# A change to a kernel

A Trainium2 kernel in Tile for eight cores. Each change is traced through the code before it is run; then its result is given, and at the end why.

## The inputs

From the reference program:

~~~python
kernel_name = 'mk_macaron_d1_jaxref_r4_3b79d4'
~~~

The reference program's inputs, by name, type and shape, before any split over the cores:

~~~text
L0_attn_x: bfloat16 [4, 1024, 256]
L0_attn_ln_g: bfloat16 [256]
L0_attn_ln_b: bfloat16 [256]
L0_attn_w_qkvb: bfloat16 [256, 1024]
L0_attn_b_qkvb: bfloat16 [1024]
L0_attn_w_out: bfloat16 [256, 256]
L0_attn_b_out: bfloat16 [256]
L0_ffn_w1_w: bfloat16 [1024, 256]
L0_ffn_w1_s: bfloat16 [1024]
L0_ffn_w2_w: bfloat16 [1024, 256]
L0_ffn_w2_s: bfloat16 [1024]
L0_ffn_h1_w: bfloat16 [1024, 1024]
L0_ffn_h1_s: bfloat16 [1024]
L0_ffn_h2_w: bfloat16 [1024, 1024]
L0_ffn_h2_s: bfloat16 [1024]
L0_ffn_w3_w: bfloat16 [256, 1024]
L0_ffn_w3_s: bfloat16 [256]
~~~

## The kernel

This version passes the check below. Parts that the changes do not touch are left out, as marked.

~~~python
import numpy as np
import concourse.bass as bass
import concourse.tile as tile
from concourse import mybir
from concourse.libnrt import (
    PhysicalAddress,
    get_dma_mask_from_physical,
    logical_to_physical_core_id,
)
from concourse.kernels.custom_comms.operand import DstId, remote_transfer
A = mybir.AluOpType
AF = mybir.ActivationFunctionType
F32 = mybir.dt.float32
BF = mybir.dt.bfloat16
POOL = mybir.EngineType.Pool
AX = mybir.AxisListType.X
T, HID, DH = 1024, 256, 1024
C = 16
H = C // 2
NB = T // C
# ... lines 21 to 27 stand in the diff
    every = ("core_a", "core_b", "hbm")
    spec = {"L0_attn_x": (("core_a", "core_b"), None, None), "L0_ffn_w3_w": (None, every)}
    for nm in ("w1", "w2", "h1", "h2"):
        spec[f"L0_ffn_{nm}_w"] = (every, None)
        spec[f"L0_ffn_{nm}_s"] = (every,)
    return spec
def _pick(ps, pd, n, taken, last=False):
    free = get_dma_mask_from_physical(ps, pd) & ~taken
# ... lines 36 to 39 left out
HOP = {("DVE", "DVE"): 130, ("DVE", "PE"): 180, ("DVE", "ACT"): 150, ("DVE", "POOL"): 160, ("PE", "PE"): 200,
       ("PE", "ACT"): 200, ("PE", "DVE"): 200, ("ACT", "PE"): 165, ("ACT", "DVE"): 145, ("ACT", "ACT"): 145,
       ("ACT", "POOL"): 150, ("POOL", "DVE"): 75, ("POOL", "PE"): 120, ("POOL", "ACT"): 90, ("POOL", "POOL"): 60}
# ... lines 43 to 46 left out
MENG = lambda c, m: "POOL" if c and m < 4 else "DVE"
# ... lines 48 to 65 left out
class Op:
    __slots__ = ("i", "eng", "dur", "fn", "deps", "outs", "need", "lat", "pr", "crit", "bufs", "first", "ready", "start", "end", "loose", "tol", "stg")
class Plan:
    def __init__(self):
        self.ops, self.writers, self.pr, self.crit, self.tol, self.tried = [], {}, 0, False, TOLP, []
    def __call__(self, eng, dur, fn, r=(), w=(), lat=0, after=()):
        o = Op()
        o.i, o.eng, o.dur, o.fn, o.lat, o.pr, o.crit = len(self.ops), eng, dur, fn, lat, self.pr, self.crit
# ... lines 74 to 76 left out
        for k in tuple(r) + tuple(after):
            for d in (self.writers.get(k, ()) if not isinstance(k, Op) else (k,)):
                if d.i not in seen:
                    seen.add(d.i)
                    o.deps.append(d)
                    d.outs.append(o)
        for k in w:
            if isinstance(k, Buf) and k not in self.writers:
# ... lines 85 to 137 left out
    def run(self):
# ... lines 139 to 162 left out
        while done < n:
            best = None
            memo.clear()
            for strict in (True, False):
                for e in engs:
# ... lines 168 to 194 left out
                    t0 = min(t for t, _ in ok)
# ... lines 196 to 243 left out
        return sorted(order, key=lambda o: (o.start, o.i))
# ... lines 245 to 249 left out
def dve(n, mode=1):
    return (66 + n / mode) / 0.96
def act(n, bias=False):
    return (62 + n) / 1.2 + (93 if bias else 0)
def pool(n):
    return 100 + 2 * n
def pe(n, k=1):
    return k * max(25, n * 0.515)
def kernel(tc, ins, outs):
    nc = tc.nc
    V, S_, G, PE, SP = nc.vector, nc.scalar, nc.gpsimd, nc.tensor, nc.sync
    x_d, out_d = ins["L0_attn_x"], outs[0]
# ... lines 262 to 273 left out
    with ExitStack() as es:
        es.enter_context(nc.allow_low_precision(reason="sums are taken in fp32, only the results are bf16"))
        cst = es.enter_context(tc.tile_pool(name="cst", bufs=1))
        psc = es.enter_context(tc.tile_pool(name="psc", bufs=1, space=bass.MemoryType.PSUM))
        P = Plan()
        def t_(name, shape, dt=BF):
            return cst.tile(shape, dt, name=name)
        rings = {}
        def buf(name, n, shape, dt=BF):
            if name not in rings:
                rings[name] = Ring([t_(f"{name}_{i}", shape, dt) for i in range(n)])
            return rings[name].new()
        bankF = Ring([psc.tile([128, 512], F32, name=f"bankF{i}") for i in range(2)])
        bankP = Ring([psc.tile([128, 512], F32, name=f"bankP{i}") for i in range(2)])
        bankA = Ring([[psc.tile([128, 4, H, 16], F32, name="bankA0"), psc.tile([128, H, H, 8], F32, name="bankA1")]])
        S_bank = psc.tile([128, 512], F32, name="S_bank")
        S_ps, spare = S_bank[:, 0:128], S_bank[:, 128:448]
        P.dummy = lambda k: PE.matmul(spare[:, 0:k], lhsT=zero[:, 0:128], rhs=zero[:, 0:k], start=False, stop=True, skip_group_check=True)
        cps = psc.tile([128, 512], F32, name="cps")
        ut_ps = cps[:, 0:128]
        W12 = t_("W12", [128, 8, 4, 128])
# ... lines 295 to 301 stand in the diff
            n = int(np.prod(shape[1:]))
            v = b()[:].bitcast(BF)[:, 0:n]
            return v
        vec = t_("vec", [128, 128])
        vech = t_("vech", [128, 128])
        vec2 = t_("vec2", [128, 128])
        cf = t_("cf", [128, 272], F32)
        ident, onesb, caus = t_("ident", [128, 128]), t_("onesb", [128, 128]), t_("caus", [128, 16])
        mhalf = t_("mhalf", [128, 1], F32)
        warm = t_("warm", [128, 1], F32)
        zero = t_("zero", [128, 512])
        row0 = t_("row0", [128, 128])
        xin = t_("xin", [128, NS, HID])
        wq_raw = t_("wq_raw", [128, 2, 4, 128])
        wout = t_("wout", [128, 2, HID])
        bout = t_("bout", [128, HID])
        raw = {"w1": t_("raw_w1", [128, 256]), "w2": t_("raw_w2", [128, 256]), "h1": t_("raw_h1", [128, 1024]),
               "h2": t_("raw_h2", [128, 1024]), "w3": t_("raw_w3", [128, 2, 128])}
        Tw = Ring([t_(f"Tw{i}", [128, H, H, 24]) for i in range(4)])
        def dma(eng, out, src, key, after=(), dur=560, kb=0.5):
            o = P(eng, dur, lambda: (SP if eng == "SP" else S_).dma_start(out=out, in_=src), r=after, lat=650)
            P("BC", 10 + kb * 2.85, lambda: None, r=[o], w=[key], lat=1900)
        V.memset(vec[:], 0.0)
        V.memset(vech[:], 0.0)
        P.pr = -1
        P("DVE", 75, lambda: V.memset(vec2[:], 0.0), w=["vec20"])
        P("DVE", 75, lambda: V.memset(mhalf[:], -0.5), w=["mhalf"])
        P("DVE", 140, lambda: V.memset(zero[:], 0.0), w=["zero"])
        P("DVE", 600, lambda: V.memset(S_bank[:], 0.0), r=["zero"], w=["S0"])
        P("DVE", 75, lambda: V.memset(row0[:], 1.0), w=["row0"])
        srow = lambda nm: ins[f"L0_ffn_{nm}_s"].rearrange("(r c) -> r c", c=128)
        pid = SP.partition_id()
        par = pid % 2
        dma("SP", vec[0:1, :], srow("w1"), "vec")
        dma("ACT", vec[1:2, :], srow("w2"), "vec")
        dma("SP", cf[:], const_d[:, :], "cf", kb=136)
        dma("ACT", vech[0:1, :], srow("h1"), "vech")
# ... lines 339 to 345 stand in the diff
        dma("SP", raw["h2"][:], ins["L0_ffn_h2_w"][:, :], "raw_h2", kb=256)
        dma("SP", raw["w3"][:], ins["L0_ffn_w3_w"].rearrange("(o p) i -> p o i", p=128), "raw_w3", kb=128)
        dma("SP", vec2[0:2, :], ins["L0_attn_ln_g"].rearrange("(r c) -> r c", c=128), "vec2", after=["vec20"])
        dma("SP", vec2[2:4, :], ins["L0_attn_ln_b"].rearrange("(r c) -> r c", c=128), "vec2", after=["vec20"])
        dma("SP", vec2[4:8, :], ins["L0_attn_b_qkvb"].rearrange("(s c) -> s c", c=256)[:, bass.ds(par * 128, 128)],
            "vec2", after=["vec20"], dur=600)
        for kt in range(2):
# ... lines 353 to 359 stand in the diff
        P("DVE", 135, lambda: V.tensor_copy(onesb[:], cf[:, 128:256]), r=["cf"], w=["onesb"])
        P("DVE", 75, lambda: V.tensor_copy(caus[:], cf[:, 256:272]), r=["cf"], w=["caus"])
        def clear(t, k, dur):
            P("DVE", dur, lambda: V.memset(t[:], 0.0), w=[k])
        P.pr = -1
        col = t_("col", [128, 8], F32)
        col2 = t_("col2", [128, 8], F32)
        def columns(src, dst, k, bank):
            b = bank.new()
            P("PE", 60, lambda: PE.transpose(bf_ps(b, [128, 128]), src[:], ident[:]), r=[k, "ident"], w=[b])
            P("DVE", 80, lambda: V.tensor_copy(dst[:], bf_ps(b, [128, 8])), r=[b], w=[k + "c"])
        columns(vec, col, "vec", bankF)
        colh = t_("colh", [128, 8], F32)
        mine = {"12": t_("m12", [128, 4, 128]), "h1": t_("mh1", [128, 8, 128]), "h2": t_("mh2", [128, 8, 128]),
                "3": t_("m3", [128, 2, 128])}
        def prep(nm, src_of, ci, extra, dst, halves, mk, bank, col=col, ck="vecc", more=()):
            dgs = []
            for o, c_ in enumerate(ci):
                d = t_(f"dg_{nm}{o}", [128, 128])
                P("DVE", 165, lambda d=d, c_=c_: V.tensor_scalar(d[:], ident[:], col[:, c_:c_ + 1], float(extra), A.mult, A.mult),
                  r=[ck, "ident"], w=["dg_" + nm])
                dgs.append(d)
            for lo, hi, eng in halves:
                b = bank.new()
                n = hi - lo
                def mm(b=b, lo=lo, hi=hi):
                    for j in range(lo, hi):
                        src, k = src_of(j)
                        PE.matmul(b()[:, (j - lo) * 128:(j - lo + 1) * 128], lhsT=src, rhs=dgs[k][:], start=True, stop=True)
                P("PE", 60 * n, mm, r=["raw_" + nm, "dg_" + nm], w=[b])
                ev = lambda b=b, lo=lo, hi=hi, n=n, eng=eng: (S_.copy if eng == "ACT" else V.tensor_copy)(
                    dst(lo, hi), b()[:, 0:n * 128])
                mk = mk if isinstance(mk, tuple) else (mk,)
                P(eng, act(n * 128) if eng == "ACT" else dve(n * 128), ev, r=[b, *more], w=list(mk) + [mk[0] + str(lo)])
# ... lines 394 to 398 left out
        prep("h1", lambda j: (raw["h1"][:, j * 128:(j + 1) * 128], 0), [0], 1.0, lambda a, b: fl(mine["h1"], a, b),
             [(0, 4, "ACT"), (4, 8, "DVE")], "mh1", bankP, colh, "vechc")
        prep("h2", lambda j: (raw["h2"][:, j * 128:(j + 1) * 128], 0), [1], 1.0, lambda a, b: fl(mine["h2"], a, b),
             [(0, 4, "ACT"), (4, 8, "DVE")], "mh2", bankP, colh, "vechc")
        P.pr = 99
        for q in range(NS):
            for z in range(0, 2048, 512):
                P("DVE", 200, lambda q=q, z=z: V.tensor_scalar(gat[q][:].rearrange("p a b -> p (a b)")[:, z:z + 512], zero[:], 1.0, None, A.mult),
                  r=["mh2", "zero"], w=["gat0"])
        P.pr = -1
        prep("w3", lambda j: (raw["w3"][:, j, :], j), [2, 3], 0.5, lambda a, b: fl(m3, a, b), [(0, 2, "DVE")], "m3", bankP, colh, "vechc", ["gat0"])
        P.pr = 4
        wq = t_("wq", [128, 2, 4, 128])
        lnb = t_("lnb", [128, 2])
        bias, biash = t_("bias", [128, 4], F32), t_("biash", [128, 1], F32)
        kbias = t_("kbias", [128, 128])
        columns(vec2, col2, "vec2", bankP)
        for kt in range(2):
            P("DVE", 330, lambda kt=kt: V.tensor_scalar(wq[:, kt], wq_raw[:, kt], col2[:, kt:kt + 1], None, A.mult),
              r=["vec2c", "wq_raw"], w=["wq"])
        P("DVE", 70, lambda: V.tensor_copy(lnb[:], col2[:, 2:4]), r=["vec2c"], w=["lnb"])
        bb_ = bankP.new()
        def bmm():
            for sg in range(4):
                for kt in range(2):
                    PE.matmul(bb_()[:, sg:sg + 1], lhsT=wq_raw[:, kt, sg, :], rhs=lnb[:, kt:kt + 1], start=kt == 0, stop=kt == 1)
        P("PE", 400, bmm, r=["lnb", "wq_raw"], w=[bb_])
        P("DVE", 75, lambda: V.tensor_tensor(bias[:], bb_()[:, 0:4], col2[:, 4:8], A.add), r=[bb_, "vec2c"], w=["bias"])
        P("DVE", 165, lambda: V.tensor_scalar(kbias[:], ident[:], bias[:, 1:2], None, A.mult), r=["bias", "ident"], w=["kbias"])
        P("DVE", 70, lambda: V.tensor_scalar(biash[:], bias[:, 3:4], 0.5, None, A.mult), r=["bias"], w=["biash"])
        qT, kT, vT = t_("qT", [128, T]), t_("kT", [128, T]), t_("vT", [128, T])
        Gc = t_("Gc", [128, NB, C])
        x1b = [t_(f"x1b{q}", [128, HID], F32) for q in range(NS)]
        oTs = [t_(f"oTs{q}", [128, 2, NT]) for q in range(NS)]
# ... lines 433 to 439 stand in the diff
            f2d = lambda t: t.rearrange("p a b -> p (a b)")
            sends = [(W12[:].rearrange("p r a b -> p r (a b)"), f2d(m12[:]), W12[:], "m12", "W12", 2920)]
            for wt, m_, k in ((WH1, mine["h1"], "h1"), (WH2, mine["h2"], "h2")):
                for z in (0, 4):
                    sends.append((wt[:, :, z:z + 4].rearrange("p r a b -> p r (a b)"), f2d(m_[:, z:z + 4]), wt[:, :, z:z + 4],
                                  f"m{k}{z}", f"W{k}{z}", 2920))
            sends.append((W3[:], f2d(m3[:]), W3[:], "m3", "W3", 1460))
            for i, (d_, s_, dst, mk, k, dur) in enumerate(sends):
                P("POOL", 120, lambda d_=d_, s_=s_, i=i: cc.remote_dma_broadcast_einops(
                    d_, s_, remote_sem=cc.sems[3 * NS + i], repeat="R p f -> S p R f"), r=[mk] + prev, w=["send" + k], lat=300)
                P("BC", dur, lambda: None, r=["send" + k], w=["in" + k], lat=1500)
                prev = ["send" + k]
            for i, (d_, s_, dst, mk, k, dur) in enumerate(sends):
                P("POOL", 60, lambda i=i, dst=dst: cc.wait_inc(cc.sems[3 * NS + i], 16, acquire=[dst]), r=["in" + k], w=[k])
            P.pr = 99
            for t in Tw.tiles:
                for z in range(0, H, 2):
                    P("DVE", 200, lambda t=t, z=z: V.tensor_scalar(t[:, z:z + 2].rearrange("p j m b -> p (j m b)"), zero[:, 0:384], 1.0, None, A.mult),
                      r=["Wh20", "zero"], w=["Tw0"])
            def pair_send(sem, srcs, dst):
                for arm in tc.SwitchCoreId([POOL], n=128):
                    lg = arm.logical
                    me = lg & 1
                    tr, taken = [], 0
                    for d in (0, 1):
                        pd = logical_to_physical_core_id(lg - me + d, arm.node_id_4, trn_type="TRN2")
                        m = _pick(arm.pa.phys, pd, 8, taken)
                        taken |= m
                        pa = PhysicalAddress.from_phys(pd)
# ... lines 469 to 537 stand in the diff
                        for o in range(4):
                            for k0 in (0, 2, 4, 6):
                                mm(a, hf, o, k0, False)
                        fin(a, hf)
                    if split:
                        bs = [bankF.new(), bankF.new()]
                        for a in bs:
                            P("PE", pe(512), lambda a=a: PE.matmul(a()[:], lhsT=zero[:, 0:128], rhs=zero[:], start=True, stop=True, skip_group_check=True),
                              r=["zero"], w=[a])
                        for hf in range(2):
                            for o in range(4):
                                for k0 in (0, 2):
                                    mm(bs[hf], hf, o, k0, True)
                        for hf in range(2):
                            for o in range(4):
                                for k0 in (4, 6):
                                    mm(bs[hf], hf, o, k0, True)
                            fin(bs[hf], hf)
                        return h2
# ... lines 557 to 569 stand in the diff
                return y
            def stage_f1(q):
                xt = lambda: xin[:, q, :]
                y = ffn(xt, [("x", q)], q == 0, q == 0)
                x1 = buf("x1", 2, [128, HID], F32)
                P("DVE", dve(256), lambda: V.tensor_tensor(x1()[:], y()[:, 0:HID], xt(), A.add), r=[y, ("x", q)], w=[x1])
                mv = stats(lambda: x1()[:], [x1])
                r1 = rsq("a", lambda: mv()[:, 1:2], [mv])
                v2, rr = buf("v2", 2, [128, 1], F32), buf("rr", 2, [128, 1], F32)
                P("DVE", 70, lambda: V.tensor_scalar(v2()[:], mv()[:, 1:2], r1()[:], r1()[:], A.mult, A.mult), r=[mv, r1], w=[v2])
                r2 = rsq("b", lambda: v2()[:], [v2])
                P("DVE", 70, lambda: V.tensor_tensor(rr()[:], r1()[:], r2()[:], A.mult), r=[r1, r2], w=[rr])
# ... lines 582 to 588 stand in the diff
                P("POOL", pool(256), lambda: G.tensor_tensor(yy()[:], yy()[:], x1()[:], A.add), r=[yy, x1], w=[yy])
                P("POOL", pool(256), lambda: G.tensor_tensor(x1b[q][:], yy()[:], bout[:], A.add), r=[yy, "bout"], w=[("x1b", q)])
            def acc_at(j):
                p = j if j >= H // 2 else H - j
                return p - H // 2, 0 if j >= H // 2 else p
            kms, kxs, tws, ats = {}, {}, {}, {}
            def stage_p(c):
                q, h, first = c // 2, c % 2, c == 0
                cs = slice(c * CH, (c + 1) * CH)
                tw = tws[c] = Tw.new()
                km = kms[c] = buf("km", 4, [128, 8, 8, C])
                kx = kxs[c] = buf("kx", 4, [128, 8, 128])
                at = ats[c] = buf("at", 4, [128, 8, CH])
                kp = bankP.new()
# ... lines 603 to 609 stand in the diff
                P("ACT", act(128, 1), lambda: S_.activation(ksq()[:], kp()[:, 0:128], AF.Square), r=[kp], w=[ksq])
                P("DVE", dve(128), lambda: V.tensor_reduce(ssq()[:], ksq()[:].rearrange("p (h d) -> p h d", d=16), AX, A.add), r=[ksq], w=[ssq])
                P("DVE", 75, lambda: V.tensor_scalar(ss2()[:], ssq()[:], 1e-12, None, A.max), r=[ssq], w=[ss2])
                P("POOL", 1620, lambda: G.tensor_tensor(rn()[:], ss2()[:], mhalf[:].to_broadcast([128, 8]), A.pow), r=[ss2, "mhalf"], w=[rn])
                P("DVE", dve(128), lambda: V.tensor_tensor(ktok()[:].rearrange("p (h d) -> p h d", d=16),
                                                           kp()[:, 0:128].rearrange("p (h d) -> p h d", d=16), bc(rn()[:], 2, 16), A.mult),
                  r=[kp, rn], w=[ktok])
                pj = bankP.new()
# ... lines 618 to 624 stand in the diff
                tb, nb = buf("tb", 2, [128, CH], F32), buf("nb", 2, [128, H, 16])
                P("ACT", act(128, 1), lambda: S_.activation(tb()[:], pj()[:, 0:128], AF.Tanh, bias=biash[:], scale=0.5), r=[pj, "biash"], w=[tb])
                for h_ in range(2):
                    P("DVE", dve(64), lambda h_=h_: V.tensor_scalar(nb()[:, :, 8 - 8 * h_:16 - 8 * h_], tb()[:].rearrange("p (b h a) -> p h a b", a=H, h=2)[:, h_], -0.5, -0.5, A.mult, A.add), r=[tb], w=[nb])
                P("ACT", act(128, 1), lambda: S_.activation(vT[:, cs], pj()[:, 128:256], AF.Identity, bias=bias[:, 2:3]), r=[pj, "bias"], w=[("vT", c)])
                P("ACT", act(128, 1), lambda: S_.activation(qT[:, cs], pj()[:, 256:384], AF.Identity, bias=bias[:, 0:1]), r=[pj, "bias"], w=[("qT", c)])
                tp = bankP.new()
                P("PE", pe(128), lambda: PE.transpose(bf_ps(tp, [128, 128]), ktok()[:], ident[:]), r=[ktok], w=[tp])
                kA = buf("kA", 2, [128, H, 16])
                for h_ in range(2):
                    P("DVE", dve(64), lambda h_=h_: V.tensor_copy(kA()[:, :, 8 - 8 * h_:16 - 8 * h_], bf_ps(tp, [128, 128]).rearrange("p (b h a) -> p h a b", a=H, h=2)[:, h_]), r=[tp], w=[kA])
                P("ACT", act(128), lambda: S_.copy(kT[:, cs], bf_ps(tp, [128, 128])), r=[tp], w=[("kT", c)])
                gp, Gb = buf("gp", 2, [128, 28, 16]), buf("Gb", 3, [128, H, H, 16])
                gq, G21 = buf("gq", 2, [128, H, H, 8]), buf("G21", 3, [128, H, H, 8])
                eg, ge = ("DVE", V) if first else ("POOL", G)
                el = lambda n: dve(n, 2) if first else pool(n)
                pieces, off = [], 0
                for w in (4, 2, 1):
                    kk = lambda w=w: kA()[:].rearrange("p (g s w) b -> p g s w b", s=2, w=w)
                    for gi in range(4 // w if w > 1 else 1):
                        n = w * w if w > 1 else 4
                        if w > 1:
                            f = lambda o=off, n=n, w=w, gi=gi, kk=kk: ge.tensor_tensor(
                                gp()[:, o:o + n, :].rearrange("p (j m) b -> p j m b", m=w), bc(kk()[:, gi, 1], 2, w), bc(kk()[:, gi, 0], 1, w), A.mult)
                        else:
                            f = lambda o=off, n=n, kk=kk: ge.tensor_tensor(gp()[:, o:o + n, :], kk()[:, :, 1, 0], kk()[:, :, 0, 0], A.mult)
# ... lines 651 to 653 left out
                ps = bankP.new()
                P("PE", pe(448), lambda: PE.matmul(ps()[:, 0:448], lhsT=onesb[:], rhs=gp()[:].rearrange("p n b -> p (n b)"), start=True, stop=True),
                  r=[gp, "onesb"], w=[ps])
                for w, gi, o, n in pieces:
                    def f(w=w, gi=gi, o=o, n=n):
                        pv = ps()[:, o * 16:(o + n) * 16]
                        nn = nb()[:].rearrange("p (g s w) b -> p g s w b", s=2, w=w)
                        if w == 1:
                            V.tensor_tensor(Gb()[:].rearrange("p j m b -> p (j m) b")[:, H::2 * H + 2, :], pv.rearrange("p (n b) -> p n b", b=16), nn[:, :, 1, 0], A.mult)
                        else:
                            j0 = gi * 2 * w + w
                            V.tensor_tensor(Gb()[:, j0:j0 + w, j0 - w:j0, :], pv.rearrange("p (j m b) -> p j m b", m=w, b=16), bc(nn[:, gi, 1], 2, w), A.mult)
                    P("DVE", dve(n * 16), f, r=[ps, nb], w=[Gb])
                kv = lambda h_: kA()[:, :, 8 - 8 * h_:16 - 8 * h_]
                P(eg, el(512), lambda: ge.tensor_tensor(gq()[:], bc(kv(1), 2, H), bc(kv(0), 1, H), A.mult), r=[kA], w=[gq])
# ... lines 669 to 671 left out
                P("ACT", act(512), lambda: S_.copy(G21()[:].rearrange("p j m b -> p (j m b)"), p2()[:]), r=[p2], w=[G21])
                P("DVE", 135, lambda: V.tensor_copy(tw()[:].rearrange("p j m b -> p (j m) b")[:, ::H + 1, 8:24], nb()[:]), r=[nb, "Tw0"], w=[tw])
                acc = bankA.new()
                for i in range(2):
                    P("PE", pe(512), lambda i=i: PE.matmul(acc()[i][:].rearrange("p j m b -> p (j m b)"), lhsT=ident[:], rhs=zero[:], start=True,
                                                           stop=True, skip_group_check=True), r=["ident", "zero"], w=[acc])
# ... lines 678 to 689 left out
                        P(eM, dve(64 * (m + 1), 2) if eM == "DVE" else pool(64 * (m + 1)), lambda: (V if eM == "DVE" else G).tensor_tensor(
                            pw(), bc(G21()[:, :, m, :], 2, m + 1), bc(tw()[:, m, 0:m + 1, 16:24], 1, H), A.mult),
                            r=[G21, tw] + ([rk[m]] if m else []), w=[pm])
# ... lines 693 to 701 left out
                            P(e2, dve(nz, 2) if e2 == "DVE" else pool(nz), lambda z=z, e2=e2, pzv=pzv: (V if e2 == "DVE" else G).tensor_tensor(
                                pzv(), bc(tw()[:, z:, z, 8:16], 2, H), bc(Mt()[:, z], 1, H - z), A.mult), r=[Mt, tw] + [rk[k_] for k_ in range(1, H)], w=[pz])
# ... lines 704 to 716 left out
                        P("DVE", dve((hi - lo) * (m + 1) * 16, 2), lambda lo=lo, hi=hi: V.tensor_tensor(
                            pv()[:, lo:hi], bc(Gb()[:, m + 1 + lo:m + 1 + hi, m, :], 2, m + 1), bc(tw()[:, m, 0:m + 1, 8:24], 1, hi - lo), A.mult),
                            r=[Gb, tw] + ([rk[m]] if m else []), w=[pr, k_])
# ... lines 720 to 741 left out
                    P("POOL", pool(512), lambda z=z: G.tensor_tensor(
                        km()[:, z:z + 4], bc(kT[:, cs].rearrange("p (b a) -> p b a", a=C)[:, z:z + 4], 2, 8), bc(ones8(), 1, 4), A.mult),
                        r=[("kT", c), "onesb"], w=[km, ("km", c, z)])
# ... lines 745 to 747 left out
                    P("PE", pe(128), lambda i=i: PE.transpose(bf_ps(xp, [128, 1024])[:, i * 128:(i + 1) * 128], blk(i), ident[:]), r=[km, ("km", c, i // 4 * 4)], w=[xp])
# ... lines 749 to 755 left out
                    def f(i=i, n=n):
                        k_ = kms[c - 1]()[:, 7].rearrange("p h a -> p (h a)") if i == 0 else blk(i - 1)
                        PE.matmul(gps()[:, i * C:(i + 1) * C], lhsT=k_, rhs=kT[:, n * C:(n + 1) * C], start=True, stop=True)
# ... lines 759 to 774 left out
            def chain(n):
                c, i = n // 8, n % 8
                ts = slice(n * C, (n + 1) * C)
                tw, kx = tws[c], kxs[c]
                w = cps[:, 128 + (n % 4) * C:128 + (n % 4 + 1) * C]
                after = [("ut", n - 1)] if n else []
                P("PE", pe(C), lambda: PE.matmul(w, lhsT=ident[:], rhs=vT[:, ts], start=True, stop=n == 0), r=[("vT", c)] + after, w=[("w0", n)])
                if n >= 2:
                    s2 = sn[n - 2]
                    P("PE", pe(C), lambda: PE.matmul(w, lhsT=s2()[:], rhs=kT[:, ts], start=False, stop=False), r=[s2, ("kT", c), ("w0", n)], w=[("w1", n)])
                if n >= 1:
                    u1 = us[n - 1]
                    P("PE", pe(C), lambda: PE.matmul(w, lhsT=u1()[:], rhs=Gc[:, n, :], start=False, stop=True),
                      r=[u1, ("Gc", c), ("w0", n), ("w1", n)], w=[("w", n)])
                wk_ = ("w", n) if n else ("w0", n)
                pt = buf("pt", 2, [128, C, C])
                if n < NB - 1:
                    u = buf("u", 3, [128, C])
                else:
                    u = buf("u", 3, [128, C])
                tdep = [wk_, tw] + [("Trow", c, m) for m in range(1, H)]
                P("DVE", dve(128), lambda: V.tensor_tensor(pt()[:, H:].rearrange("p j (g m) -> p g j m", g=2), tw()[:, :, :, i:16:8].rearrange("p j m g -> p g j m"),
                                                           bc(w.rearrange("p (g m) -> p g m", g=2), 2, H), A.mult), r=tdep + [("T21", c)], w=[pt, ("pt", n, 8)])
                P("DVE", dve(64), lambda: V.tensor_tensor(pt()[:, 0:H, 0:H], tw()[:, :, :, 16 + i], bc(w[:, 0:H], 1, H), A.mult), r=tdep, w=[pt, ("pt", n, 0)])
                for lo, hi in ((8, 16), (0, 8)):
                    P("DVE", dve(8 * hi), lambda lo=lo, hi=hi: V.tensor_reduce(u()[:, lo:lo + 8], pt()[:, lo:lo + 8, 0:hi], AX, A.add),
                      r=[pt, ("pt", n, lo)], w=[u])
                ue = buf("ue", 2, [128, 8, C])
                us[n] = buf("us", 18, [128, 128])
                P("DVE", 135, lambda: V.tensor_tensor(ue()[:], bc(u()[:], 1, 8), ones8(), A.mult), r=[u, "onesb"], w=[ue])
                P("PE", pe(128), lambda: PE.matmul(ut_ps, lhsT=ue()[:].rearrange("p h a -> p (h a)"), rhs=ident[:], start=True, stop=True),
                  r=[ue, wk_], w=[("ut", n)])
                v = us[n]
                P("ACT", act(128), lambda: S_.copy(v()[:], ut_ps), r=[("ut", n)], w=[v])
# ... lines 809 to 815 left out
                sn[n] = buf("snc", 3, [128, 128]) if i == 7 else buf("sn", 4, [128, 128])
# ... lines 817 to 819 left out
                P("ACT", act(128), lambda: S_.copy(e()[:], S_ps), r=[("S", n)], w=[e, ("sev", n)])
                P.pr = nxt
                P.crit = True
            def chunk_out(c):
                cs = slice(c * CH, (c + 1) * CH)
                q = c // 2
                at, op = ats[c], bankP.new(jump=True)
                vs = [us[c * 8 + i] for i in range(8)]
                def f():
                    if c > 0:
                        PE.matmul(op()[:, 0:128], lhsT=snc[c]()[:], rhs=qT[:, cs], start=True, stop=True, skip_group_check=True)
                    for i in range(8):
# ... lines 832 to 858 stand in the diff
                        pd = logical_to_physical_core_id(lg - me, arm.node_id_4, trn_type="TRN2")
# ... lines 860 to 883 stand in the diff
                for o in order:
                    n0 = len(nc.cur_bb.bb.instructions)
                    o.fn()
                    l = [x.name for x in nc.cur_bb.bb.instructions[n0:] if str(x.engine).split('.')[-1] != 'Unassigned']
                    print("PLAN", o.i, o.eng, round(o.start), round(o.dur), getattr(o,'stg','d'), o.crit, o.fn.__qualname__.replace('kernel.<locals>.','').replace('<locals>.',''), ','.join(l))
~~~

## The check

Each version is built for the chip and then run in the instruction-level simulator with its race detector on. The run must end, and the outputs must be finite and agree with the reference within bounds. A version can fail by a data race, a semaphore race, a deadlock, NaN or inf, wrong values, a read of memory that it has not written, or a refusal by the build. The simulator fills memory that was never written with NaN and refuses most reads of bytes that still belong to an earlier tile. Tile gives a tile its slot at its first write; tiles of one tag take their slots in the order in which the code first writes them, while other ready work may be reordered; a deadlock over slots is found when the kernel is built.

## Change 1, to the kernel above

~~~diff
--- before.py
+++ after.py
@@ -21,7 +21,7 @@
 L = 256
 NS = T // L
 NT = L // 2
-NBS = L // C
+HT = NT // 2
 CH = 128
 LN_EPS = 1e-5
 def input_shard_spec():
@@ -295,7 +295,7 @@
         WH1 = t_("WH1", [128, 8, 8, 128])
         WH2 = t_("WH2", [128, 8, 8, 128])
         W3 = t_("W3", [128, 8, 256])
-        zr = [t_(f"zr{q}", [128, 2, 2, NT]) for q in range(NS)]
+        zr = [t_(f"zr{q}", [128, 2, 2, 2, HT]) for q in range(NS)]
         orr = [t_(f"orr{q}", [128, 2, NT]) for q in range(NS)]
         gat = [t_(f"gat{q}", [128, 8, HID]) for q in range(NS)]
         def bf_ps(b, shape):
@@ -339,7 +339,10 @@
         for nm in ("w1", "w2"):
             dma("SP", raw[nm][:], ins[f"L0_ffn_{nm}_w"][:, :], "raw_" + nm, kb=64)
         dma("ACT", raw["h1"][:], ins["L0_ffn_h1_w"][:, :], "raw_h1", kb=256)
-        dma("SP", xin[:, 0, :], x_d[0, bass.ds(par * NT, NT), :], ("x", 0), dur=1500, kb=64)
+        def xload(q, dur):
+            for u in range(2):
+                dma("SP", xin[u * HT:(u + 1) * HT, q, :], x_d[0, bass.ds(par * HT + (q * 2 + u) * CH, HT), :], ("x", q), dur=dur if u == 0 else 560, kb=32)
+        xload(0, 1500)
         dma("ACT", vech[1:2, :], srow("h2"), "vech")
         dma("ACT", vech[2:4, :], srow("w3"), "vech")
         P("ACT", 1400, lambda: S_.activation(warm[:], mhalf[:], AF.Gelu), r=["mhalf"], w=["warm"])
@@ -353,7 +356,7 @@
             dma("SP", wq_raw[:, kt], ins["L0_attn_w_qkvb"][kt * 128:(kt + 1) * 128, :]
                 .rearrange("p (s c) -> p s c", c=256)[:, :, bass.ds(par * 128, 128)], "wq_raw", dur=660, kb=256)
         for q in range(1, NS):
-            dma("SP", xin[:, q, :], x_d[0, bass.ds(par * NT + q * L, NT), :], ("x", q), dur=600, kb=64)
+            xload(q, 600)
         dma("SP", wout[:], ins["L0_attn_w_out"].rearrange("(k p) o -> p k o", p=128), "wout", kb=140)
         dma("SP", bout[:], ins["L0_attn_b_out"][:].partition_broadcast(128), "bout", kb=64)
         P("DVE", 135, lambda: V.tensor_copy(ident[:], cf[:, 0:128]), r=["cf"], w=["ident"])
@@ -433,7 +436,7 @@
         u_last = t_("u_last", [128, C])
         ones8 = lambda: onesb[:].rearrange("p (h a) -> p h a", a=C)
         with tc.collective(replica_groups=[list(range(8))],
-                           shared_outs=[t[:] for t in [W12, WH1, WH2, W3] + zr + orr + gat], sems=3 * NS + 6) as cc:
+                           shared_outs=[t[:] for t in [W12, WH1, WH2, W3] + zr + orr + gat], sems=3 * NS + 8) as cc:
             P.pr = -1
             P("POOL", 900, lambda: None, lat=4200, w=["entered"])
             prev = ["entered"]
@@ -469,69 +472,77 @@
                         tr.append(remote_transfer(dst_ids=[DstId(rid=pa.rid, pnc=pa.pnc)], dma_engine_mask=m,
                                                   remote_sem=sem.sem, src=srcs(d), dst=dst(me)))
                     cc.remote_dma_fused(tr)
-            def stats(xt, key):
+            ALL, kept = slice(0, NT), {}
+            def stats(xt, key, ts=ALL):
                 st, mv = buf("st", 2, [128, 6], F32), buf("mv", 3, [128, 2], F32)
-                P("DVE", 335, lambda: V.bn_stats(st()[:], xt()), r=key, w=[st])
-                P("DVE", 80, lambda: V.bn_aggr(mv()[:], st()[:]), r=[st], w=[mv])
+                P("DVE", 335, lambda: V.bn_stats(st()[ts], xt()), r=key, w=[st])
+                P("DVE", 80, lambda: V.bn_aggr(mv()[ts], st()[ts]), r=[st], w=[mv])
                 return mv
-            def rsq(nm, v, key):
+            def rsq(nm, v, key, ts=ALL):
                 e, o = buf(nm + "e", 2, [128, 1], F32), buf(nm + "o", 3, [128, 1], F32)
-                P("DVE", 70, lambda: V.tensor_scalar(e()[:], v(), LN_EPS, None, A.add), r=key, w=[e])
-                P("POOL", 505, lambda: G.tensor_tensor(o()[:], e()[:], mhalf[:, 0:1], A.pow), r=[e, "mhalf"], w=[o])
+                P("DVE", 70, lambda: V.tensor_scalar(e()[ts], v(), LN_EPS, None, A.add), r=key, w=[e])
+                P("POOL", 505, lambda: G.tensor_tensor(o()[ts], e()[ts], mhalf[ts, 0:1], A.pow), r=[e, "mhalf"], w=[o])
                 return o
-            def transp(n, nm):
+            def transp(n, nm, ts=ALL):
+                N, ms = ts.stop - ts.start, slice(0, ts.stop)
                 b, nT = bankP.new(jump=True), buf(nm, 2, [128, 2, 128])
                 def f():
                     for kt in range(2):
-                        PE.transpose(bf_ps(b, [128, 256])[:, kt * 128:(kt + 1) * 128], n()[:, kt * 128:(kt + 1) * 128], ident[:])
+                        PE.transpose(bf_ps(b, [128, 256])[:, kt * 128:kt * 128 + ts.stop], n()[ms, kt * 128:(kt + 1) * 128], ident[ms, ms])
                 P("PE", pe(128, 2), f, r=[n, "ident"], w=[b])
-                P("ACT", act(256), lambda: S_.copy(nT()[:].rearrange("p a b -> p (a b)"), bf_ps(b, [128, 256])), r=[b], w=[nT])
+                P("ACT", act(2 * N), lambda: S_.copy(nT()[:, :, 0:N], bf_ps(b, [128, 256]).rearrange("p (a b) -> p a b", a=2)[:, :, ts]), r=[b], w=[nT])
                 return nT
-            def ffn(xt, key, fast, split=False):
-                mv = stats(xt, key)
-                rs = rsq("f", lambda: mv()[:, 1:2], [mv])
-                n = buf("n", 2, [128, HID])
-                P("DVE", 256, lambda: V.tensor_scalar(n()[:], xt(), mv()[:, 0:1], rs()[:], A.subtract, A.mult),
+            def ffn(xt, key, fast, split=False, ts=ALL):
+                N = ts.stop - ts.start
+                mv = stats(xt, key, ts)
+                rs = rsq("f", lambda: mv()[ts, 1:2], [mv], ts)
+                if N == NT:
+                    n, hl = buf("n", 2, [128, HID]), buf("H2T", 2, [128, 8, 128])
+                else:
+                    if not kept:
+                        kept.update(n=buf("n3", 1, [128, HID]), hl=buf("H2T3", 1, [128, 8, 128]))
+                    n, hl = kept["n"], kept["hl"]
+                P("DVE", 256, lambda: V.tensor_scalar(n()[ts], xt(), mv()[ts, 0:1], rs()[ts], A.subtract, A.mult),
                   r=list(key) + [mv, rs], w=[n])
-                nT = transp(n, "nT")
+                nT = transp(n, "nT", ts)
                 h0 = buf("h1T", 2, [128, 8, 128])
                 def glu(hf):
                     a, b = bankF.new(), (bankP.new(jump=True) if GLUP else bankF.new())
                     def mm(dst, w0, o):
                         def f():
                             for kt in range(2):
-                                PE.matmul(dst()[:, o * 128:(o + 1) * 128], lhsT=W12[:, hf * 4 + o, w0 + kt, :],
-                                          rhs=nT()[:, kt, :], start=kt == 0, stop=kt == 1)
-                        P("PE", pe(128, 2), f, r=[nT, "W12"], w=[dst])
+                                PE.matmul(dst()[:, o * N:(o + 1) * N], lhsT=W12[:, hf * 4 + o, w0 + kt, :],
+                                          rhs=nT()[:, kt, 0:N], start=kt == 0, stop=kt == 1)
+                        P("PE", pe(N, 2), f, r=[nT, "W12"], w=[dst])
                     for o in range(4):
                         mm(a, 0, o)
                     for o in range(4):
                         mm(b, 2, o)
                     th, bs_, tm = buf("th", 2, [128, 512], F32), buf("bs", 2, [128, 512]), buf("tm", 2, [128, 512])
-                    P("ACT", act(512), lambda: S_.activation(th()[:], a()[:], AF.Tanh, scale=0.5), r=[a], w=[th])
-                    P("ACT", act(512), lambda: S_.copy(bs_()[:], b()[:]), r=[b], w=[bs_])
+                    P("ACT", act(4 * N), lambda: S_.activation(th()[:, 0:4 * N], a()[:, 0:4 * N], AF.Tanh, scale=0.5), r=[a], w=[th])
+                    P("ACT", act(4 * N), lambda: S_.copy(bs_()[:, 0:4 * N], b()[:, 0:4 * N]), r=[b], w=[bs_])
                     for z in range(2):
-                        sl = slice(z * 256, z * 256 + 256)
-                        P("DVE", dve(256), lambda sl=sl: V.scalar_tensor_tensor(tm()[:, sl], th()[:, sl], 1.0, a()[:, sl], A.add, A.mult),
+                        sl = slice(z * 2 * N, (z + 1) * 2 * N)
+                        P("DVE", dve(2 * N), lambda sl=sl: V.scalar_tensor_tensor(tm()[:, sl], th()[:, sl], 1.0, a()[:, sl], A.add, A.mult),
                           r=[th, a], w=[tm])
-                    hv = lambda: h0()[:, hf * 4:hf * 4 + 4, :].rearrange("p a b -> p (a b)")
+                    hv = lambda: h0()[:, hf * 4:hf * 4 + 4, 0:N]
+                    v4 = lambda t: t()[:, 0:4 * N].rearrange("p (a b) -> p a b", a=4)
                     if fast:
-                        P("DVE", dve(512, 2), lambda: V.tensor_tensor(hv(), tm()[:], bs_()[:], A.mult), r=[tm, bs_], w=[h0])
+                        P("DVE", dve(4 * N, 2), lambda: V.tensor_tensor(hv(), v4(tm), v4(bs_), A.mult), r=[tm, bs_], w=[h0])
                     else:
-                        P("POOL", pool(512), lambda: G.tensor_tensor(hv(), tm()[:], bs_()[:], A.mult), r=[tm, bs_], w=[h0])
+                        P("POOL", pool(4 * N), lambda: G.tensor_tensor(hv(), v4(tm), v4(bs_), A.mult), r=[tm, bs_], w=[h0])
                 glu(0)
                 glu(1)
-                def layer(nm, wt, h):
-                    h2 = buf(nm + "T", 2, [128, 8, 128])
+                def layer(nm, wt, h, h2, t0):
                     key = "Wh1" if nm == "H1" else "Wh2"
                     def mm(a, hf, o, k0, z):
                         def f():
                             for kt in range(k0, k0 + 2):
-                                PE.matmul(a()[:, o * 128:(o + 1) * 128], lhsT=wt[:, hf * 4 + o, kt, :], rhs=h()[:, kt, :],
+                                PE.matmul(a()[:, o * N:(o + 1) * N], lhsT=wt[:, hf * 4 + o, kt, :], rhs=h()[:, kt, 0:N],
                                           start=kt == 0 and not z, stop=kt == 7 or z, skip_group_check=z)
-                        P("PE", pe(128, 2), f, r=[h, key + str(k0 // 4 * 4)], w=[a])
+                        P("PE", pe(N, 2), f, r=[h, key + str(k0 // 4 * 4)], w=[a])
                     def fin(a, hf):
-                        P("ACT", act(512), lambda: S_.activation(h2()[:, hf * 4:hf * 4 + 4, :].rearrange("p a b -> p (a b)"), a()[:], AF.Gelu),
+                        P("ACT", act(4 * N), lambda: S_.activation(h2()[:, hf * 4:hf * 4 + 4, t0:t0 + N], a()[:, 0:4 * N].rearrange("p (a b) -> p a b", a=4), AF.Gelu),
                           r=[a], w=[h2])
                     def half(hf):
                         a = bankF.new()
@@ -557,13 +568,13 @@
                     half(0)
                     half(1)
                     return h2
-                h1 = layer("H1", WH1, h0)
-                h = layer("H2", WH2, h1)
+                h1 = layer("H1", WH1, h0, buf("H1T", 2, [128, 8, 128]), 0)
+                h = layer("H2", WH2, h1, hl, ts.start)
                 y = bankF.new()
                 def mm3(k0):
                     def f():
                         for kt in range(k0, k0 + 2):
-                            PE.matmul(y()[:, 0:HID], lhsT=h()[:, kt, :], rhs=W3[:, kt, :], start=kt == 0, stop=kt == 7)
+                            PE.matmul(y()[0:ts.stop, 0:HID], lhsT=h()[:, kt, 0:ts.stop], rhs=W3[:, kt, :], start=kt == 0, stop=kt == 7)
                     P("PE", pe(256, 2), f, r=[h, "W3"], w=[y])
                 for k0 in range(0, 8, 2):
                     mm3(k0)
@@ -582,7 +593,7 @@
                 z = buf("z", 2, [128, HID])
                 P("DVE", 330, lambda: V.tensor_scalar(z()[:], x1()[:], mv()[:, 0:1], rr()[:], A.subtract, A.mult), r=[x1, mv, rr], w=[z])
                 zT = transp(z, "zT")
-                P("POOL", 400, lambda: pair_send(cc.sems[q], lambda d: zT()[:], lambda me: zr[q][:, me]), r=[zT], w=[("zs", q)], lat=2300)
+                P("POOL", 400, lambda: pair_send(cc.sems[q], lambda d: zT()[:].rearrange("p k (u t) -> p k u t", u=2), lambda me: zr[q][:, :, :, me, :]), r=[zT], w=[("zs", q)], lat=2300)
                 P("POOL", 60, lambda: cc.wait_inc(cc.sems[q], 16, acquire=[zr[q][:]]), r=[("zs", q)], w=[("zr", q)])
                 yy = buf("yy", 2, [128, HID], F32)
                 P("POOL", pool(256), lambda: G.tensor_scalar(yy()[:], x1()[:], mv()[:, 0:1], r1()[:], A.subtract, A.mult), r=[x1, mv, r1], w=[yy])
@@ -603,7 +614,7 @@
                 def mk():
                     PE.matmul(kp()[:, 0:128], lhsT=row0[:], rhs=kbias[:], start=True, stop=False)
                     for kt in range(2):
-                        PE.matmul(kp()[:, 0:128], lhsT=zr[q][:, h, kt, :], rhs=wq[:, kt, 1, :], start=False, stop=kt == 1)
+                        PE.matmul(kp()[:, 0:128], lhsT=zr[q][:, kt, h].rearrange("p s t -> p (s t)"), rhs=wq[:, kt, 1, :], start=False, stop=kt == 1)
                 P("PE", pe(128, 3), mk, r=[("zr", q), "wq", "kbias", "row0"], w=[kp])
                 ksq, ssq, ss2, rn = buf("ksq", 2, [128, 128], F32), buf("ssq", 2, [128, 8], F32), buf("ss2", 2, [128, 8], F32), buf("rn", 2, [128, 8], F32)
                 ktok = buf("ktok", 2, [128, 128])
@@ -618,7 +629,7 @@
                 def mp(i, sg):
                     def f():
                         for kt in range(2):
-                            PE.matmul(pj()[:, i * 128:(i + 1) * 128], lhsT=wq[:, kt, sg, :], rhs=zr[q][:, h, kt, :], start=kt == 0, stop=kt == 1)
+                            PE.matmul(pj()[:, i * 128:(i + 1) * 128], lhsT=wq[:, kt, sg, :], rhs=zr[q][:, kt, h].rearrange("p s t -> p (s t)"), start=kt == 0, stop=kt == 1)
                     P("PE", pe(128, 2), f, r=[("zr", q), "wq"], w=[pj])
                 for i, sg in enumerate((3, 2, 0)):
                     mp(i, sg)
@@ -832,27 +843,33 @@
                         PE.matmul(op()[:, i * C:128], lhsT=vs[i]()[:], rhs=at()[:, i, i * C:], start=c == 0 and i == 0,
                                   stop=True, skip_group_check=True)
                 P("PE", pe(128) * 6, f, r=vs + [at, ("at", c), ("qT", c)] + ([snc[c]] if c else []), w=[op])
-                P("ACT", act(128), lambda: S_.activation(oTs[q][:, c % 2, :], op()[:, 0:128], AF.Copy, scale=-1.0), r=[op], w=[("oT", q)])
+                P("ACT", act(128), lambda: S_.activation(oTs[q][:, :, c % 2 * HT:(c % 2 + 1) * HT], op()[:, 0:128].rearrange("p (d t) -> p d t", d=2), AF.Copy, scale=-1.0),
+                  r=[op], w=[("oT", q, c % 2 if q == NS - 1 else 2)])
             def stage_c(c):
                 P.crit = True
                 for n in range(c * 8, c * 8 + 8):
                     chain(n)
                 P.crit = False
-            def stage_x(q):
-                P("POOL", 400, lambda: pair_send(cc.sems[NS + q], lambda d: oTs[q][:, d, :], lambda me: orr[q][:, me, :]), r=[("oT", q)], w=[("os", q)], lat=2300)
-                P("POOL", 60, lambda: cc.wait_inc(cc.sems[NS + q], 16, acquire=[orr[q][:]]), r=[("os", q)], w=[("or", q)])
-            def stage_f2(q):
+            def part(q, u):
+                return slice(0, NT) if u == 2 else slice(u * HT, (u + 1) * HT)
+            def stage_x(q, u=2):
+                sem, ts = cc.sems[3 * NS + 6 if u == 1 else NS + q], part(q, u)
+                P("POOL", 400, lambda: pair_send(sem, lambda d: oTs[q][:, d, ts], lambda me: orr[q][:, me, ts]), r=[("oT", q, u)], w=[("os", q, u)], lat=2300)
+                P("POOL", 60, lambda: cc.wait_inc(sem, 16, acquire=[orr[q][:, :, ts]]), r=[("os", q, u)], w=[("or", q, u)])
+            def stage_f2(q, u=2):
+                ts = part(q, u)
+                ms = slice(0, ts.stop)
                 ps = bankP.new(jump=True)
                 def f():
                     for sg in range(2):
-                        PE.matmul(ps()[:, 0:HID], lhsT=orr[q][:, sg, :], rhs=wout[:, sg, :], start=sg == 0, stop=sg == 1)
-                P("PE", pe(256, 2), f, r=[("or", q), "wout"], w=[ps])
+                        PE.matmul(ps()[ms, 0:HID], lhsT=orr[q][:, sg, ms], rhs=wout[:, sg, :], start=sg == 0, stop=sg == 1)
+                P("PE", pe(256, 2), f, r=[("or", q, u), "wout"], w=[ps])
                 x2, xo = buf("x2", 2, [128, HID], F32), buf("xo", 2, [128, HID])
-                P("DVE", dve(256), lambda: V.tensor_tensor(x2()[:], ps()[:, 0:HID], x1b[q][:], A.add), r=[ps, ("x1b", q)], w=[x2])
-                y = ffn(lambda: x2()[:], [x2], q == NS - 1)
-                P("DVE", dve(256), lambda: V.tensor_tensor(xo()[:], y()[:, 0:HID], x2()[:], A.add), r=[y, x2], w=[xo])
+                P("DVE", dve(256), lambda: V.tensor_tensor(x2()[ts], ps()[ts, 0:HID], x1b[q][ts], A.add), r=[ps, ("x1b", q)], w=[x2])
+                y = ffn(lambda: x2()[ts], [x2], q == NS - 1, ts=ts)
+                P("DVE", dve(256), lambda: V.tensor_tensor(xo()[ts], y()[ts, 0:HID], x2()[ts], A.add), r=[y, x2], w=[xo])
                 def send():
-                    sem = cc.sems[2 * NS + q]
+                    sem = cc.sems[3 * NS + 7 if u == 1 else 2 * NS + q]
                     for arm in tc.SwitchCoreId([POOL], n=128):
                         lg = arm.logical
                         me = lg % 8
@@ -860,24 +877,26 @@
                         pa = PhysicalAddress.from_phys(pd)
                         m = _pick(arm.pa.phys, pd, 8, 0, last=bool(me & 1))
                         cc.remote_dma_fused([remote_transfer(dst_ids=[DstId(rid=pa.rid, pnc=pa.pnc)], dma_engine_mask=m,
-                                                             remote_sem=sem.sem, src=xo()[:], dst=gat[q][:, me, :])])
+                                                             remote_sem=sem.sem, src=xo()[ts], dst=gat[q][ts, me, :])])
                         if me == 0:
-                            cc.wait_inc(sem, 64, acquire=[gat[q][:]])
-                P("POOL", 2500, send, r=[xo], w=[("gat", q)])
-                for b in range(4):
-                    P("SP", 400, lambda b=b: SP.dma_start(out=out_d[b, q * L:(q + 1) * L, :].rearrange("(h p) f -> p h f", p=128),
-                                                          in_=gat[q][:, 2 * b:2 * b + 2, :]), r=[("gat", q)], w=[("out", q)])
+                            cc.wait_inc(sem, 64, acquire=[gat[q][ts]])
+                P("POOL", 2500, send, r=[xo], w=[("gat", q, u)])
+                for v in range(2) if u == 2 else (u,):
+                    for b in range(4):
+                        P("SP", 400, lambda b=b, v=v: SP.dma_start(out=out_d[b, q * L + v * CH:q * L + (v + 1) * CH, :].rearrange("(h p) f -> p h f", p=HT),
+                                                                   in_=gat[q][v * HT:(v + 1) * HT, 2 * b:2 * b + 2, :]), r=[("gat", q, u)], w=[("out", q)])
             pri = PRI
             P1, P2, P3, P4, P5, P6, P7, f1, f2, f3, g0, g1, g2 = pri
             stages = [(stage_f1, 0, 5), (stage_p, 0, 6), (stage_p, 1, P1), (stage_c, 0, 0), (stage_f1, 1, f1), (stage_p, 2, P2), (stage_c, 1, 0),
                       (stage_p, 3, P3), (chunk_out, 0, 1), (stage_f1, 2, f2), (stage_c, 2, 0), (stage_p, 4, P4), (chunk_out, 1, 1), (stage_x, 0, 1),
                       (stage_f1, 3, f3), (stage_c, 3, 0), (stage_p, 5, P5), (chunk_out, 2, 1), (stage_f2, 0, g0), (stage_c, 4, 0), (stage_p, 6, P6),
                       (chunk_out, 3, 1), (stage_x, 1, 1), (stage_f2, 1, g1), (stage_c, 5, 0), (stage_p, 7, P7), (chunk_out, 4, 1), (stage_c, 6, 0),
-                      (chunk_out, 5, 1), (stage_x, 2, 1), (stage_f2, 2, g2), (chunk_out, 6, 1), (stage_c, 7, 0), (chunk_out, 7, 1), (stage_x, 3, 1), (stage_f2, 3, 80)]
+                      (chunk_out, 5, 1), (stage_x, 2, 1), (stage_f2, 2, g2), (chunk_out, 6, 1), (stage_x, (3, 0), 1), (stage_c, 7, 0),
+                      (stage_f2, (3, 0), 80), (chunk_out, 7, 1), (stage_x, (3, 1), 1), (stage_f2, (3, 1), 80)]
             for f, a_, pr in stages:
                 P.pr = pr
                 P.stg = f.__name__ + str(a_)
-                f(a_)
+                f(*a_) if isinstance(a_, tuple) else f(a_)
             order = P.best()
             with tc.manual_schedule():
                 print("MARKLEN", P.length)
~~~

### Trace

1. The hunks, in order.
 - Constants: `NBS` goes and `HT = NT // 2` = 64 comes.
 - `zr[q]` goes from [128,2,2,128] to [128,2,2,2,64], the same 1024 bytes per partition.
 - `xload` fills `xin` with two 64-row DMAs per quarter.
 - `sems` grows from 3*NS+6 to 3*NS+8.
 - `stats`, `rsq`, `transp` and `ffn` take a token slice `ts`, and `layer` a start `t0`. New one-slot rings `n3` and `H2T3` are held in `kept`.
 - The z send, `mk` and `mp` use the new `zr` index order.
 - `chunk_out`, `stage_x`, `stage_f2`, the gather and the output DMAs take a half `u`. Quarter 3 runs as (3,0) and (3,1).

2. `NBS`: no printed line uses it. Omitted lines cannot be checked here.

3. Token map. `x_d[0, bass.ds(par * HT + (q * 2 + u) * CH, HT), :]` goes to partitions u*64..u*64+63.
 - q=0, u=0: rows 0-63 on par 0 and 64-127 on par 1. Middle, q=2, u=1: 640-703 and 704-767. Last, q=3, u=1, par 1: 960-1023, ending exactly at 1024.
 - Both DMAs write key `("x", q)`, so `stats` on `xt()` follows both. All 128 partitions are covered.

4. z exchange. `zT()[:]` [128,2,128] viewed as `p k (u t) -> p k u t` is [128,2,2,64], and `zr[q][:, :, :, me, :]` has the same shape.
 - The two senders fill s=0 and s=1, which is the whole tile.
 - The reader `zr[q][:, kt, h].rearrange("p s t -> p (s t)")` gets [128,128], stride 1, with token s*64+t of chunk 2q+h. That is the order of step 3. Both `mk` and `mp` use kt before h, as the new layout has it.
 - The wait stays 16: two senders, eight engines each by `_pick(..., 8, taken)`. It acquires all of `zr[q]`.

5. Attention return. `op()[:,0:128]` viewed `p (d t)` puts the chunk's first 64 tokens at d=0. They go to `oTs[q][:, d, (c%2)*64 ...]`, then to core d at `orr[q][:, me, ts]`. Column u*64+t therefore matches row u*64+t of `x1b`.
 - Keys: for q<3 both chunks write `("oT", q, 2)` and `stage_x(q)` reads it. For q=3, chunk 6 writes `("oT",3,0)` and chunk 7 `("oT",3,1)`. `stage_x((3,0))` is created after `chunk_out(6)`, and (3,1) after `chunk_out(7)`, so each key has a writer.

6. Could semaphores be shared? NS=4.
 - z uses 0-3, oT uses 4-7, gather uses 8-11, and the six weight sends use 12-17. The new ones are `3 * NS + 6` = 18 and `3 * NS + 7` = 19. With 20 allocated, index 19 is the last. (3,0) uses 7 and 11. No index serves two waits.
 - The gather wait is 64: eight senders times eight, once per half, on distinct semaphores.

7. Does a Pool wait create a cycle across cores? Core 0 waits for 64 inside the send of (3,0), before its later Pool work.
 - Other cores' gather sends for (3,0) need only oT half 0, which each core sent before its own wait for that half.
 - All cores run one planned order. If pair_send (3,1) stands after the gather, the peers' gather (3,0) precedes their wait (3,1) too. If it stands before, it is already sent. No wait points back.

8. `ffn` with u=0: ts=0:64, N=64.
 - `n()[0:64]` is written. The transpose takes `n()[0:64]`, a 128-column piece, with `ident[0:64,0:64]`, giving PSUM [128,64] at bf16 columns kt*128.
 - ACT reads `[:, :, 0:64]` only, just those columns, so unwritten columns 64-127 stay unread.
 - `nT[:, :, 0:64]`, `a` columns 0-255, `th`, `bs_` and `tm` 0:256 in two slices of 128, and `h0[:, 4hf:4hf+4, 0:64]` all match in write and read.
 - H1 goes to `H1T[..., 0:64]`, H2 to `H2T3[..., 0:64]`. `mm3` has lhsT [128,64] and writes `y()[0:64]`.

9. `ffn` with u=1: ts=64:128, ms=0:128.
 - The transpose reads all of `n3`. Are rows 0-63 written? `kept` is non-empty now, so `n` is the Buf that (3,0) wrote. `r=[n]` collects both writers, so the transpose follows both. With the shared Buf those rows are written.
 - ACT then takes columns 64:128 into `nT[:, :, 0:64]`, and H2 writes `H2T3[..., 64:128]` through `t0 = ts.start`. `mm3` reads 0:128, both halves, with M=128 and output partitions 0-127. Only `y()[ts]` is used afterwards.
 - WAR: the u=1 write of `n3` rows 64-127 and of `H2T3` columns 64-127 is disjoint from what u=0 reads.

10. `stage_f2` (3,1) reads `orr[3][:, sg, 0:128]` but lists only `("or",3,1)`. Could it run before half 0 is acquired?
 - wait(3,0) depends on chunk 6 and its send. wait(3,1) needs chunk 7, which needs stage_c(7) of eight chained blocks. So the plan likely starts wait(3,0) well before.
 - With wait(3,0) emitted first, its `acquire=[orr[q][:, :, ts]]` is a tracked write of half 0 and the PE read is ordered after it. Even a stale value would land only in PSUM rows 0-63, which `ps()[ts]` discards, although the check would object.

11. Operands starting at partition 64: x2, `ps`, `x1b`, `st`, `mv`, `e`, `o`, `mhalf[ts]` and `xo` all start at 64, so VectorE inputs share a quadrant, as the Trainium skill's VectorE page wants. The Pool power has SBUF operands only, all three starting at 64. bn_stats reads `x2()[ts]`, 64 by 256.

12. PSUM bits. With N=64, four groups of 64 columns share a bank, each opening with start at kt==0. The Trainium skill's PSUM page says a start clears the whole bank's bits, so the groups must run one after another; `for o` outside `for k0` gives that order at creation, with the readiness keys equal for every o by then. The plan's internal tie-breaking is left out. All outputs are fp32 except the transposes, which have unit step and even runs, so their elements land in place.

13. Gather and output. `xo()[ts]` goes to `gat[q][ts, me, :]`. The output for v takes `gat[q][v*64:(v+1)*64, 2b:2b+2, :]`, [64,2,256], to rows q*256+v*128 viewed `(h p) f` with p=64: row h*64+p, the map of step 3. For u=2 both v are written after the one wait; for halves v=u. The DRAM rows are disjoint. `xo` slots run 0,1,0,1,0, so (3,1) reuses f2(2)'s slot, two sends back.

14. Space: `n3` adds 512 bytes and `H2T3` 2048, 2.5 KiB in all. The full total cannot be formed from the printed lines. No PSUM tile is added.

15. Weighing: every layout closes end to end, and counts and semaphores are consistent. The riskiest new access is the u=1 transpose over all 128 rows of `n`, closed by `n, hl = kept["n"], kept["hl"]`. Next is the half-0 read of `orr` in step 10, closed only by the plan's timing. What remains is the unseen planner and space. The forecast is a pass.

Verdict before the run: it passes the check (chance of passing: 80 in 100).

### Result

The version was refused by the build.

~~~text
AssertionError: expected contiguous dims after the partition dim: ap=[[512, 128], [256, 2], [128, 2], [1, 64]]
~~~

## Trying a fix

The message says that the dimensions after the partition dimension must be contiguous, and gives `[[512, 128], [256, 2], [128, 2], [1, 64]]`. The changed `zr[q]` is [128,2,2,2,64]: 512 elements per partition, with steps 256, 128, 64 and 1. Fixing `me` on its fourth axis, as `zr[q][:, :, :, me, :]` does, leaves exactly these pairs: four runs of 64, each followed by the other sender's run. Before the change `zr[q][:, me]` was one run of 256. The `pair_send` of `stage_f1` sets the fault off. `oTs[q][:, d, ts]`, `orr[q][:, me, ts]` and `gat[q][ts, me, :]` are each one run. A repair needs the sender outermost again, while `mk` as written needs a chunk's 64 tokens from both senders side by side in its stationary operand. A local copy per chunk supplies both, without changing the semaphore count or giving the stationary operand two free dimensions.

~~~diff
--- before.py
+++ after.py
@@ -296,5 +296,5 @@
         WH2 = t_("WH2", [128, 8, 8, 128])
         W3 = t_("W3", [128, 8, 256])
-        zr = [t_(f"zr{q}", [128, 2, 2, 2, HT]) for q in range(NS)]
+        zr = [t_(f"zr{q}", [128, 2, 2, NT]) for q in range(NS)]
         orr = [t_(f"orr{q}", [128, 2, NT]) for q in range(NS)]
         gat = [t_(f"gat{q}", [128, 8, HID]) for q in range(NS)]
@@ -594,5 +594,5 @@
                 P("DVE", 330, lambda: V.tensor_scalar(z()[:], x1()[:], mv()[:, 0:1], rr()[:], A.subtract, A.mult), r=[x1, mv, rr], w=[z])
                 zT = transp(z, "zT")
-                P("POOL", 400, lambda: pair_send(cc.sems[q], lambda d: zT()[:].rearrange("p k (u t) -> p k u t", u=2), lambda me: zr[q][:, :, :, me, :]), r=[zT], w=[("zs", q)], lat=2300)
+                P("POOL", 400, lambda: pair_send(cc.sems[q], lambda d: zT()[:], lambda me: zr[q][:, me]), r=[zT], w=[("zs", q)], lat=2300)
                 P("POOL", 60, lambda: cc.wait_inc(cc.sems[q], 16, acquire=[zr[q][:]]), r=[("zs", q)], w=[("zr", q)])
                 yy = buf("yy", 2, [128, HID], F32)
@@ -612,9 +612,12 @@
                 at = ats[c] = buf("at", 4, [128, 8, CH])
                 kp = bankP.new()
+                zc = buf("zc", 2, [128, 2, 128])
+                P("DVE", dve(256), lambda: V.tensor_copy(zc()[:].rearrange("p k (s t) -> p k s t", s=2),
+                                                         zr[q][:, :, :, h * HT:(h + 1) * HT].rearrange("p s k t -> p k s t")), r=[("zr", q)], w=[zc])
                 def mk():
                     PE.matmul(kp()[:, 0:128], lhsT=row0[:], rhs=kbias[:], start=True, stop=False)
                     for kt in range(2):
-                        PE.matmul(kp()[:, 0:128], lhsT=zr[q][:, kt, h].rearrange("p s t -> p (s t)"), rhs=wq[:, kt, 1, :], start=False, stop=kt == 1)
-                P("PE", pe(128, 3), mk, r=[("zr", q), "wq", "kbias", "row0"], w=[kp])
+                        PE.matmul(kp()[:, 0:128], lhsT=zc()[:, kt, :], rhs=wq[:, kt, 1, :], start=False, stop=kt == 1)
+                P("PE", pe(128, 3), mk, r=[zc, "wq", "kbias", "row0"], w=[kp])
                 ksq, ssq, ss2, rn = buf("ksq", 2, [128, 128], F32), buf("ssq", 2, [128, 8], F32), buf("ss2", 2, [128, 8], F32), buf("rn", 2, [128, 8], F32)
                 ktok = buf("ktok", 2, [128, 128])
@@ -630,6 +633,6 @@
                     def f():
                         for kt in range(2):
-                            PE.matmul(pj()[:, i * 128:(i + 1) * 128], lhsT=wq[:, kt, sg, :], rhs=zr[q][:, kt, h].rearrange("p s t -> p (s t)"), start=kt == 0, stop=kt == 1)
-                    P("PE", pe(128, 2), f, r=[("zr", q), "wq"], w=[pj])
+                            PE.matmul(pj()[:, i * 128:(i + 1) * 128], lhsT=wq[:, kt, sg, :], rhs=zc()[:, kt, :], start=kt == 0, stop=kt == 1)
+                    P("PE", pe(128, 2), f, r=[zc, "wq"], w=[pj])
                 for i, sg in enumerate((3, 2, 0)):
                     mp(i, sg)
~~~

Each sender again writes one run of 256 elements, with the count still 16. The copy puts token s*64+t of chunk 2q+h at `zc` column s*64+t, bit for bit, behind the acquiring wait. The new ring costs 1 KiB per partition beside the 2.5 KiB already added, and the plan gains eight VectorE copies. Space, the planner's order and a second fault behind the refusal, above all in the half-quarter path, are the remaining risks. Chance of passing: 70 in 100.

The patched version passed the check.

The run confirms the repair; the patched version was not run on a chip. It cures the fault for the check, keeping the token map and the split last quarter but giving up direct reads of `zr[q]`. "each followed by the other sender's run" fails for core 1's last run, which ends the row. "A repair needs the sender outermost again" is too strong: sending each 64-element run separately, recounted, was never tried. No other printed slice needs mending.

## Why change 1 failed

The rule, that the dims after the partition dim be contiguous, comes from the message alone; the call that applies it is likely `remote_dma_fused`. Before the change the sender was the outermost free dimension of `zr`. Four of the six weight sends name gapped destinations, `wt[:, :, z:z+4]`, but go through `remote_dma_broadcast_einops`, where the part for one `r` is a dense run of 512 elements.

On a chip. The build refuses this version, so no program exists and nothing reaches a chip.

The trace in hindsight. Step 4 handled the right line and passed over the fault. It found that source and destination have the same shape and that the two senders fill the whole tile. Both are true, but the strides of one sender's slice were never written out, and it was assumed that the remote send takes any strided destination.

Step 7 is false as argued: it has core 0 wait for 64 before its later Pool work. By default `cc.wait_inc` executes nothing and holds no engine; later accesses to the acquired buffers wait, so that cycle had no basis to begin with.

The concern in step 10 was not the cause: it is about order during a run, and the build refused this version before any run. The patched version passes with the read of `orr[q][:, sg, ms]` and its `("or", q, u)` unchanged.

To carry over. When a change re-lays out a buffer that a fused remote transfer writes, write out the [step, count] list of each sender's destination slice and check that the dims after the partition dim merge into one run; equal shapes do not show this.
